# A change to a kernel

A Trainium2 kernel in raw Bass for eight cores. Each change is traced through the code before it is run; then its result is given, and at the end why.

## The inputs

From the reference program:

~~~python
kernel_name = 'mk_sandwich_d1_jaxref_1024_b5df21'
~~~

The reference program's inputs, by name, type and shape, before any split over the cores:

~~~text
L0_attn_x: float32 [4, 4096, 1024]
L0_attn_w_qkv: float32 [3072, 1024]
L0_attn_b_qkv: float32 [3072]
L0_attn_w_out: float32 [1024, 1024]
L0_attn_b_out: float32 [1024]
L0_attn_omega: float32 [2, 16, 64, 32]
L0_attn_quad_nodes: float32 [2]
L0_attn_quad_weights: float32 [2]
L0_ffn_rail_maker: float32 [4, 64, 16, 16]
L0_ffn_rail_up_proj: float32 [4, 64, 64, 16]
L0_ffn_w_cproj: float32 [1024, 16384]
~~~

## The kernel

This version passes the check below. Parts that the changes do not touch are left out, as marked.

~~~python
import numpy as np
from collections import Counter
from contextlib import ExitStack
import concourse.bass as bass
import concourse.mybir as mybir
from concourse.bass_utils import run_bass_kernel_spmd
F32 = mybir.dt.float32
BF16 = mybir.dt.bfloat16
AF = mybir.ActivationFunctionType
ALU = mybir.AluOpType
AP = bass.AP
B, T, DM = 4, 4096, 1024
NOWN = 2048
DB = 8
EPS = 1e-5
E20 = float(np.exp(np.float32(20.0)))
EM20 = float(np.exp(np.float32(-20.0)))
INV_SQRT32 = float(np.float32(1.0) / np.float32(np.sqrt(np.float32(32.0))))
NSCALE = float(2.0 ** 20)
LN_NS_HALF = float(10.0 * np.log(2.0))
NB, NC = 16, 8
NT = 16
NG = 16
STR = [(g, tb) for tb in range(4) for g in range(2)] + [(g, tb) for g in range(2, NG) for tb in range(4)]
NSTR = len(STR)
NA = 6
SEMS = (
    "din", "deye", "dcst", "dcs2", "dwk0", "dwk1", "dwv0", "dwv1", "dwq", "dwo", "drt", "dbf", "dlo",
    "dxl0", "dxl1", "dao0", "dao1", "dai0", "dai1", "dxt0", "dxt1", "dx10", "dx11", "dl3",
    "dwc0", "dwc1", "dlt", "dxr0", "dxr1", "dxr2", "dxr3", "dout",
    "v_sv", "a_sv", "v_ini", "a_hi", "v_lo", "v_cst", "v_st1", "a_rs1", "v_lnx", "p_tx", "v_tx", "a_tx",
    "p_k", "a_zk", "a_sqk", "p_nk", "v_nk", "a_rnk", "p_mk", "v_znk", "a_fk", "v_fk",
    "p_tk", "v_tk", "p_q", "a_zq", "a_sqq", "p_nq", "v_nq", "a_rnq", "p_bq", "v_znq", "p_mq",
    "a_fq", "v_fq", "p_v", "a_v", "p_S", "a_S", "p_ks", "v_ks", "p_x", "v_A", "p_c", "v_ctx",
    "p_tc", "v_tc", "p_o", "a_o", "v_sh", "v_s2", "a_r2", "v_x1", "v_s3", "a_r3", "v_lt",
    "p_tl", "a_tl", "p_rb", "v_rb", "p_ra", "a_ge", "p_cp", "v_oa", "v_sm", "a_rf", "v_nmf",
    "a_ap", "v_fin",
)
HEADS = ((0, 6), (6, 12), (12, 16))
def p_order(b):
    if b < 0:
        return []
    if b == 0:
        return ([("TX", 0, 0), ("TX", 0, 1)] + [("K", 0, i) for i in range(4)]
                + [("TX", 1, 0), ("TX", 1, 1)] + [("K", 1, i) for i in range(4)]
# ... lines 46 to 120 left out
P_USE = [u for b in range(-1, NB + 1) for u in p_order(b)]
F_USE = [u for b in range(NB + 1) for u in f_order(b)]
P_BANK = {u: i % 3 for i, u in enumerate(P_USE)}
F_BANK = {u: i % 2 for i, u in enumerate(F_USE)}
def v_count(b, j):
    if b < 2:
        return 4 * (j // 2) + 2 * b + j % 2 + 1
    return 4 * b + j + 1
def nk_count(b, h):
    return 2 * b + h + 1 if b < NC else NC + b + 1
def build_nc():
    nc = bass.Bass("TRN2", target_bir_lowering=False)
    def dram_in(name, shape):
        return nc.dram_tensor(name, list(shape), F32, kind="ExternalInput")
# ... lines 135 to 145 left out
    wcT = dram_in("wcT", (16384, DM))
# ... lines 147 to 152 left out
    y_out = nc.dram_tensor("y_out", [NOWN, DM], F32, kind="ExternalOutput")
    x1_dr = nc.dram_tensor("x1_dr", [NOWN, DM], F32)
    ao_dr = nc.dram_tensor("ao_dr", [NOWN, DM], F32)
    ln3_dr = nc.dram_tensor("ln3_dr", [4 * 128, DM], BF16)
    es = ExitStack()
    with es:
        def sb(n, shp, dt):
            return es.enter_context(nc.sbuf_tensor(n, list(shp), dt))
# ... lines 161 to 176 left out
        cst_b = sb("cst_b", (128, 3), F32)
        nc.const_aps.register(F32, EPS, cst_b[:, 0:1])
        nc.const_aps.register(F32, LN_NS_HALF, cst_b[:, 2:3])
        st6 = sb("st6", (128, 24), F32)
        mv1 = sb("mv1", (128, 4), F32)
        rs1 = sb("rs1", (128, 4), F32)
        st2 = sb("st2", (128, 12), F32)
        mv2 = sb("mv2", (128, 2 * NT), F32)
        mv3 = sb("mv3", (128, 4), F32)
        rs2 = sb("rs2", (128, 2 * NT), F32)
        rs3 = sb("rs3", (128, 4), F32)
        cm2 = sb("cm2", (128, NT), F32)
        smf = sb("smf", (128, 12), F32)
        rsf = sb("rsf", (128, 12), F32)
        kc_run = sb("kc_run", (128, 8), F32)
        dnm = sb("dnm", (128, 12), F32)
        nrmK = sb("nrmK", (128, 32), F32)
        rnK = sb("rnK", (128, 32), F32)
        es_rmt = ExitStack()
        rmt_bf = es_rmt.enter_context(nc.sbuf_tensor("rmt_bf", [16, 4096], BF16))
        es_rmt.close()
        xt = [sb("xt0", (128, DM), F32), sb("xt1", (128, DM), F32)]
        ai = [sb("ai0", (128, DM), F32), sb("ai1", (128, DM), F32)]
        lnt = [sb("lnt0", (128, DM), BF16), sb("lnt1", (128, DM), BF16)]
        S = {s: es.enter_context(nc.semaphore("sem_" + s)) for s in SEMS}
        with nc.psum_tensor("psS", [128, 512], F32) as psS, \
             nc.psum_tensor("psX", [128, 1024], F32) as psX, \
             nc.psum_tensor("psF0", [128, 512], F32) as psF0, \
             nc.psum_tensor("psF1", [128, 512], F32) as psF1, \
             nc.psum_tensor("psP0", [128, 512], F32) as psP0, \
             nc.psum_tensor("psP1", [128, 512], F32) as psP1, \
             nc.psum_tensor("psP2", [128, 512], F32) as psP2:
            psF, psP = [psF0, psF1], [psP0, psP1, psP2]
        with nc.psum_tensor("ps_below", [128, 5 * 512], F32), \
             nc.psum_tensor("psPt0", [128, 1024], BF16) as psPt0, \
             nc.psum_tensor("psPt1", [128, 1024], BF16) as psPt1, \
             nc.psum_tensor("psPt2", [128, 1024], BF16) as psPt2:
            psPt = [psPt0, psPt1, psPt2]
        psB = es.enter_context(nc.psum_tensor("psB", [128, 2048], F32))
        psZ = es.enter_context(nc.psum_tensor("psZ", [128, 2048], F32))
        es_attn = ExitStack()
        def sba(n, shp, dt):
            return es_attn.enter_context(nc.sbuf_tensor(n, list(shp), dt))
# ... lines 220 to 235 left out
        def sbo(n, shp, dt):
            return es_own.enter_context(nc.sbuf_tensor(n, list(shp), dt))
# ... lines 238 to 251 left out
        with nc.sbuf_tensor("rut_bf", [16, 16384], BF16) as rut_bf:
            pass
        with nc.sbuf_tensor("bvo_f", [1, 2 * DM], F32) as bvo_f, \
             nc.sbuf_tensor("bvo_lo", [1, 2 * DM], BF16) as bvo_lo:
# ... lines 256 to 259 left out
        wcb = [wc0, sb("wc1", (128, 8 * 1024), BF16)]
        l3 += [sb("l3_%d" % i, (128, 4 * 1024), BF16) for i in range(2, 4)]
        hb = [sb("h%d" % i, (128, 8 * 512), BF16) for i in range(3)]
        oacc = sb("oacc", (128, 16 * 1024), F32)
        x1t = [xt[0], ai[0], xt[1], ai[1]]
        def tensor_program(t):
            n = Counter()
            heldP, heldF = {}, {}
            def p_bank(use, freed, count):
                assert P_USE[n["P"]] == use
                n["P"] += 1
                k = P_BANK[use]
                if k in heldP:
                    t.wait_ge(S[heldP[k][0]], heldP[k][1])
                heldP[k] = (freed, count)
                return k
            def f_bank(use, freed, count):
                assert F_USE[n["F"]] == use
                n["F"] += 1
                k = F_BANK[use]
                if k in heldF:
                    t.wait_ge(S[heldF[k][0]], heldF[k][1])
                heldF[k] = (freed, count)
                return psF[k]
            def turn(bank, src):
                for db in range(DB):
                    m = t.transpose(psPt[bank][:, db * 128:(db + 1) * 128],
                                    src[:, db * 128:(db + 1) * 128], eye_bf[:, :])
                return m
            def tx(b, tt):
                freed = ("v_tx", 2 * b + tt + 1) if b <= NC else ("a_tx", 2 * (b - NC - 1) + tt + 1)
                k = p_bank(("TX", b, tt), *freed)
                t.wait_ge(S["v_lnx"], 2 * b + tt + 1)
                turn(k, lnx[tt]).then_inc(S["p_tx"], 1)
            def tk(a, c):
                k = p_bank(("TK", a, c), "v_tk", 2 * (a - NC) + c + 1)
                t.wait_ge(S["v_fk"], 2 * a + 2)
                turn(k, kT[a % 2][:, c * 1024:c * 1024 + 1024]).then_inc(S["p_tk"], 1)
            def tc(a, c):
                k = p_bank(("TC", a, c), "v_tc", 2 * (a - NC) + c + 1)
                t.wait_ge(S["v_ctx"], 6 * (a - NC) + 3 * c + 3)
                turn(k, ctx[c]).then_inc(S["p_tc"], 1)
            def tl(k):
                bank = p_bank(("TL", 0, k), "a_tl", k + 1)
                t.wait_ge(S["v_lt"], k + 1)
                turn(bank, lnt[k % 2]).then_inc(S["p_tl"], 1)
            def proj(k, w, b, i, jj):
                for db in range(DB):
                    c = db * 1024 + (2 * i + jj) * 128
                    m = t.matmul(psP[k][:, jj * 256:(jj + 1) * 256], w[:, c:c + 128],
                                 AP(xT[b % 2], db * 128, [[2048, 128], [1024, 2], [1, 128]]),
                                 start=(db == 0), stop=(db == DB - 1))
                return m
# ... lines 313 to 327 left out
            def proj_q(b, i, jj):
                if jj == 0:
                    p_bank(("Q", b, i), "a_zq", 4 * (b - NC) + i + 1)
                    if b == NC and i == 0:
                        t.wait_ge(S["dwq"], 16)
                m = proj(P_BANK["Q", b, i], wq_bf, b, i, jj)
                if jj:
                    m.then_inc(S["p_q"], 1)
# ... lines 336 to 352 left out
            def norm_k(b, h, halves):
                ps = f_bank(("NK", b, h), "v_nk", nk_count(b, h))
                t.wait_ge(S["a_sqk"], 2 * b + halves[-1] + 1)
                for hf in halves:
                    for tt in range(2):
                        for q in range(4):
                            sc, c = (4 * hf + q) * 256 + tt * 128, 16 * hf + 8 * tt + 2 * q
                            m = t.matmul(ps[:, c:c + 2], sq[:, sc:sc + 128], sel2_bf[:, :],
                                         start=True, stop=True)
                m.then_inc(S["p_nk"], 1)
            def om_k(b, u):
                h, tt = u // 2, u % 2
                ps = f_bank(("MK", b, u), "v_znk", 4 * b + u + 1)
                t.wait_ge(S["a_zk"], 4 * b + 2 * h + 2)
                for q in range(4):
                    jb = 4 * h + q
                    m = t.matmul(ps[:, q * 128:(q + 1) * 128],
                                 zK[:, jb * 256 + tt * 128:jb * 256 + tt * 128 + 128],
                                 omega_bf[:, jb * 128:(jb + 1) * 128], start=True, stop=True)
                m.then_inc(S["p_mk"], 1)
            def norm_q(b):
                ps = f_bank(("NQ", b, 0), "v_nq", b - NC + 1)
                t.wait_ge(S["a_sqq"], 2 * (b - NC) + 2)
                for jb in range(8):
                    g = jb % 4
                    m = t.matmul(ps[32 * g:32 * g + 32, 0:256], selN_bf[:, jb * 32:jb * 32 + 32],
                                 sq[:, jb * 256:(jb + 1) * 256], start=(jb < 4), stop=(jb >= 4),
                                 tile_position=(0, 32 * g), skip_group_check=True)
                m.then_inc(S["p_nq"], 1)
            def spread(ps, rn, i):
                for jj in range(2):
                    jb = 2 * i + jj
                    m = t.matmul(ps[:, jj * 256:(jj + 1) * 256], selT_bf[:, jb * 128:(jb + 1) * 128],
                                 rn[:, :], start=True, stop=True)
                return m
            def spread_q(a, i):
                ps = f_bank(("BQ", a, i), "v_znq", 4 * (a - NC) + i + 1)
                t.wait_ge(S["a_rnq"], a - NC + 1)
                spread(ps, rnQ, i).then_inc(S["p_bq"], 1)
            def om(ps, zn, i):
                for jj in range(2):
                    jb = 2 * i + jj
                    c = (i % 2) * 512 + jj * 256
                    m = t.matmul(ps[:, jj * 256:(jj + 1) * 256], omega_bf[:, jb * 128:(jb + 1) * 128],
                                 zn[:, c:c + 256], start=True, stop=True)
                return m
            def om_q(a, i):
                ps = f_bank(("MQ", a, i), "a_fq", 4 * (a - NC) + i + 1)
                t.wait_ge(S["v_znq"], 4 * (a - NC) + i + 1)
                om(ps, znQ, i).then_inc(S["p_mq"], 1)
# ... lines 403 to 417 left out
            def key_sums(a, c, chunks):
                n["ks"] += 1
                ps = f_bank(("KS", a, c), "v_ks", n["ks"])
                t.wait_ge(S["v_fk"], 2 * a + 2)
                for p in range(8):
                    for cc in chunks:
                        kc = cc * 1024 + p * 128
                        m = t.matmul(ps[:, p:p + 1], kT[a % 2][:, kc:kc + 128], onec[:, :],
                                     start=(cc == chunks[0]), stop=(cc == chunks[-1]))
                m.then_inc(S["p_ks"], 1)
# ... lines 428 to 443 left out
            def context(a, c, g):
                u = 6 * (a - NC) + 3 * c + g
                ps = psP[p_bank(("C", a, 3 * c + g), "v_ctx", u + 1)]
                t.wait_ge(S["v_A"], 4 * (a - NC) + 2 * c + (1 if g == 0 else 2))
                t.wait_ge(S["a_S"], 1 + 2 * (a - NC) + c)
                t.wait_ge(S["v_ks"], NC + 2 * (a - NC) + c)
# ... lines 450 to 475 left out
            def rails_build(r):
                if r:
                    t.wait_ge(S["v_rb"], r)
                else:
                    t.wait_ge(S["drt"], 32)
                for q in range(8):
                    for rg in range(4):
                        fc = (r * 8 + q) * 4 + rg
                        hr = (fc // 32) * 64 + 2 * (fc % 32)
                        m = t.matmul(psX[rg * 32:(rg + 1) * 32, q * 128:(q + 1) * 128],
# ... lines 486 to 488 left out
                                     skip_group_check=True)
                m.then_inc(S["p_rb"], 1)
            t.wait_ge(S["deye"], 16)
            tx(0, 0)
# ... lines 493 to 708 left out
            def rails_batch(k):
# ... lines 710 to 712 left out
                if k:
                    t.wait_ge(S["a_ge"], k)
                if st == 0:
                    t.wait_ge(S["dlt"], 16 * 4)
                t.wait_ge(S["a_tl"], n["tl"])
                for rg in range(4):
                    m = t.matmul(psZ[:, rg * 512:(rg + 1) * 512],
                                 railsM[rg * 32:(rg + 1) * 32, (c0 // 4) * 128:(c0 // 4) * 128 + 128],
                                 AP(l3[tb], rg * 32 * 4096 + ((c0 // 4) % 8) * 128,
                                    [[4096, 32], [1024, 4], [1, 128]]),
                                 start=True, stop=True, tile_position=(rg * 32, 0))
                m.then_inc(S["p_ra"], 1)
                n["ra"] += 1
            def late_tl(k):
                t.wait_ge(S["a_ge"], n["ra"])
                t.wait_ge(S["v_lt"], k + 1)
                turn(0, lnt[k % 2]).then_inc(S["p_tl"], 1)
                n["tl"] = k + 1
            def c_proj(T):
                st, tt = T // 4, T % 4
                grp = STR[st][0]
                if tt == 0:
                    t.wait_ge(S["dwc%d" % (grp % 2)], 16 * (grp // 2 + 1))
                if T >= 2:
                    t.wait_ge(S["v_oa"], T - 1)
                for cc in range(8):
                    if tt == 0 and cc % 4 == 0:
                        t.wait_ge(S["a_ge"], 2 * st + cc // 4 + 1)
                    for oh in range(2):
                        c = (T % 2) * 1024 + oh * 512
                        m = t.matmul(psB[:, c:c + 512],
                                     hb[st % 3][:, cc * 512 + tt * 128:cc * 512 + tt * 128 + 128],
                                     wcb[grp % 2][:, cc * 1024 + oh * 512:cc * 1024 + oh * 512 + 512],
                                     start=(cc == 0), stop=(cc == 7))
                m.then_inc(S["p_cp"], 1)
            t.wait_ge(S["a_o"], 4 * NC)
            t.wait_ge(S["v_A"], 4 * NC)
# ... lines 750 to 763 left out
        def vector_program(v):
            def stats(dst, src, slot):
                v.bn_stats(st6[:, 12 * slot:12 * slot + 6], src[:, 0:512])
                v.bn_stats(st6[:, 12 * slot + 6:12 * slot + 12], src[:, 512:1024])
                v.drain()
                return v.bn_aggr(dst, st6[:, 12 * slot:12 * slot + 12])
            def ln1_stats(b, tt):
                v.wait_ge(S["dxl%d" % tt], 16 * (b + 1))
                stats(mv1[:, 2 * tt:2 * tt + 2], xl[tt], tt).then_inc(S["v_st1"], 1)
            def ln1_apply(b, tt):
                v.wait_ge(S["a_rs1"], b + 1)
                if b:
                    v.wait_ge(S["p_tx"], 2 * (b - 1) + tt + 1)
                v.tensor_scalar(lnx[tt][:, :], xl[tt][:, :], mv1[:, 2 * tt:2 * tt + 1],
                                rs1[:, 2 + tt:3 + tt], op0=ALU.subtract,
                                op1=ALU.mult).then_inc(S["v_lnx"], 1)
            def tx(b, tt):
                v.wait_ge(S["p_tx"], 2 * b + tt + 1)
                if b >= 2:
                    v.wait_ge(S["p_v"], v_count(b - 2, 3))
                v.tensor_copy(xT[b % 2][:, tt * 1024:tt * 1024 + 1024],
                              psPt[P_BANK["TX", b, tt]][:, :]).then_inc(S["v_tx"], 1)
            def tk(a, c):
                v.wait_ge(S["p_tk"], 2 * (a - NC) + c + 1)
                if a > NC:
                    v.wait_ge(S["p_x"], 4 * (a - NC))
                v.tensor_copy(kf[:, c * 1024:c * 1024 + 1024],
                              psPt[P_BANK["TK", a, c]][:, :]).then_inc(S["v_tk"], 1)
            def tc(a, c):
                v.wait_ge(S["p_tc"], 2 * (a - NC) + c + 1)
                if a > NC:
                    v.wait_ge(S["p_o"], 4 * (a - 1 - NC) + 2 * c + 2)
                v.tensor_copy(ctxT[c][:, :], psPt[P_BANK["TC", a, c]][:, :]).then_inc(S["v_tc"], 1)
            def norm_k(b, h, halves):
                c = slice(16 * halves[0], 16 * halves[-1] + 16)
                v.wait_ge(S["p_nk"], nk_count(b, h))
                v.tensor_scalar(nrmK[:, c], psF[F_BANK["NK", b, h]][:, c],
                                1e-24, NSCALE, op0=ALU.max, op1=ALU.mult).then_inc(S["v_nk"], 1)
            def norm_q(b):
                v.wait_ge(S["p_nq"], b - NC + 1)
                v.tensor_scalar(nrmQ[:, :], psF[F_BANK["NQ", b, 0]][:, 0:256], 1e-24, NSCALE,
                                op0=ALU.max, op1=ALU.mult).then_inc(S["v_nq"], 1)
            def zn_k(b, u):
                h, tt = u // 2, u % 2
                v.wait_ge(S["p_mk"], 4 * b + u + 1)
                if tt == 0:
                    v.wait_ge(S["a_rnk"], nk_count(b, h))
                    if b or h:
                        v.wait_ge(S["a_fk"], 2 * b + h)
                v.tensor_tensor(AP(pk, tt * 512, [[1024, 128], [64, 8], [1, 64]]),
                                AP(psF[F_BANK["MK", b, u]], 0, [[512, 128], [64, 8], [1, 64]]),
                                AP(rnK, 16 * h + 8 * tt, [[32, 128], [1, 8], [0, 64]]),
                                op=ALU.mult).then_inc(S["v_znk"], 1)
            def zn_q(a, i):
                u = 4 * (a - NC) + i
                v.wait_ge(S["p_bq"], u + 1)
                if u >= 2:
                    v.wait_ge(S["p_mq"], u - 1)
                v.tensor_tensor(znQ[:, (i % 2) * 512:(i % 2) * 512 + 512], zQ[:, i * 512:i * 512 + 512],
                                psF[F_BANK["BQ", a, i]][:, :], op=ALU.mult).then_inc(S["v_znq"], 1)
            def feat_k(b, h):
                v.wait_ge(S["a_fk"], 2 * b + h + 1)
                if h == 0 and b >= 2:
                    v.wait_ge(S["p_S"], 2 * (b - 1))
                    v.wait_ge(S["p_ks"], b - 1 if b - 2 < NC else NC + 2 * (b - 1 - NC))
                v.tensor_scalar(eK[:, :], eK[:, :], E20, EM20, op0=ALU.min, op1=ALU.max)
                v.drain()
                v.tensor_tensor(AP(kT[b % 2], h * 512, [[2048, 128], [1024, 2], [1, 512]]),
                                AP(sK, 0, [[1024, 128], [512, 2], [1, 512]]),
                                AP(eK, 0, [[1024, 128], [512, 2], [1, 512]]),
                                op=ALU.mult).then_inc(S["v_fk"], 1)
            def feat_q(a, i):
                v.wait_ge(S["a_fq"], 4 * (a - NC) + i + 1)
                if a > NC and i == 0:
                    v.wait_ge(S["p_c"], 6 * (a - NC))
                e = eQ[:, (i % 2) * 512:(i % 2) * 512 + 512]
                s = sQ[:, (i % 2) * 512:(i % 2) * 512 + 512]
                v.tensor_scalar(e, e, E20, EM20, op0=ALU.min, op1=ALU.max)
                v.drain()
                v.tensor_tensor(qf[:, i * 512:i * 512 + 512], s, e,
                                op=ALU.mult).then_inc(S["v_fq"], 1)
            def key_sums(a, c, k):
                v.wait_ge(S["p_ks"], k)
                v.tensor_tensor(kc_run[:, :], kc_run[:, :], psF[F_BANK["KS", a, c]][:, 0:8], op=ALU.add)
                v.drain()
                v.tensor_copy(AP(S_sb, 64, [[1056, 64], [132, 8]]), kc_run[0:64, :])
                v.tensor_copy(AP(S_sb, 64 * 1056 + 130, [[1056, 64], [132, 8]]),
                              kc_run[64:128, :]).then_inc(S["v_ks"], 1)
            def mask(a, c, h):
                k = 4 * (a - NC) + 2 * c + h
                v.wait_ge(S["p_x"], k + 1)
                if k >= 2:
                    v.wait_ge(S["p_c"], 6 * (a - NC) + 3 * (c - 1) + (2 if h == 0 else 3))
                v.tensor_tensor(AP(Am, h * 1024, [[2048, 128], [128, 8], [1, 128]]),
                                AP(psX, 0, [[1024, 128], [128, 8], [1, 128]]),
                                AP(tri_bf, 0, [[128, 128], [0, 8], [1, 128]]),
                                op=ALU.mult).then_inc(S["v_A"], 1)
            def context(a, c, g):
                u = 6 * (a - NC) + 3 * c + g
# ... lines 863 to 872 left out
                v.tensor_tensor(AP(ctx[c], h0 * 64, [[DM, 128], [64, nh], [1, 64]]),
                                AP(ps, 0, [[512, 128], [65, nh], [1, 64]]),
                                AP(dnm, 6, [[12, 128], [1, nh], [0, 64]]),
                                op=ALU.mult).then_inc(S["v_ctx"], 1)
            def o_stats(a, j):
                hh, oh = 4 * (a - NC) + j, j % 2
                k = hh // 2
                v.wait_ge(S["a_o"], hh + 1)
                if oh == 0 and k:
                    v.drain()
                v.bn_stats(st2[:, 6 * oh:6 * oh + 6], ao[oh][:, :]).then_inc(S["v_sh"], 1)
                if oh:
                    v.drain()
                    v.bn_aggr(mv2[:, 2 * k:2 * k + 2], st2[:, 0:12]).then_inc(S["v_s2"], 1)
            def out_resid(k):
                r = k % 2
                v.wait_ge(S["a_r2"], k + 1)
                v.wait_ge(S["dai%d" % r], 16 * (k // 2 + 1))
                v.wait_ge(S["dxt%d" % r], 16 * (k // 2 + 1))
                v.scalar_tensor_tensor(xt[r][:, :], ai[r][:, :], rs2[:, NT + k:NT + k + 1], xt[r][:, :],
                                       op0=ALU.mult, op1=ALU.add).then_inc(S["v_x1"], 1)
                v.tensor_tensor(cm2[:, k:k + 1], mv2[:, 2 * k:2 * k + 1], rs2[:, NT + k:NT + k + 1],
                                op=ALU.mult)
            def out_stats(k):
                v.drain()
                stats(mv3[:, 2 * (k % 2):2 * (k % 2) + 2], xt[k % 2], k % 2).then_inc(S["v_s3"], 1)
            def out_norm(k):
                tt = k % 2
                v.wait_ge(S["a_r3"], k + 1)
                if k >= 2:
                    v.wait_ge(S["p_tl"], k - 1)
                v.tensor_scalar(lnt[tt][:, :], xt[k % 2][:, :], mv3[:, 2 * tt:2 * tt + 1],
                                rs3[:, 2 + tt:3 + tt], op0=ALU.subtract,
                                op1=ALU.mult).then_inc(S["v_lt"], 1)
            def rails_build(r):
                v.wait_ge(S["p_rb"], r + 1)
                v.tensor_tensor(AP(railsM, r * 1024, [[4096, 128], [128, 8], [1, 128]]),
                                AP(psX, 0, [[1024, 128], [128, 8], [1, 128]]),
                                AP(diagmask_bf, 0, [[128, 128], [0, 8], [1, 128]]),
                                op=ALU.mult).then_inc(S["v_rb"], 1)
            v.memset(small_f[:, 0:12], 1.0)
            v.memset(cst_b[:, 0:1], EPS)
# ... lines 915 to 936 left out
            v.tensor_tensor(bvo_lo[:, :], bvo_f[:, :], biasrows[0:1, :],
                            op=ALU.subtract).then_inc(S["v_lo"], 1)
            ln1_apply(1, 0)
            ln1_apply(1, 1)
# ... lines 941 to 943 left out
            v.tensor_scalar(svecs[:, 9:12], svecs[:, 6:9], cscale_sb[:, 0:1], None,
                            op0=ALU.mult).then_inc(S["v_cst"], 1)
            norm_k(0, 0, (0,))
            zn_k(0, 0)
# ... lines 948 to 1098 left out
            out_norm(6)
            out_norm(7)
            def add_x1(tile, h0, h1):
                r = tile % 4
                c = tile * 1024
                v.wait_ge(S["a_ap"], tile + 1 if tile < NT - 1 else tile + h0 // 512 + 1)
                v.wait_ge(S["dxr%d" % r], 16 * (tile // 4 + 1))
                v.tensor_tensor(oacc[:, c + h0:c + h1], oacc[:, c + h0:c + h1], x1t[r][:, h0:h1],
                                op=ALU.add).then_inc(S["v_fin"], 1)
            def last_bias(tile):
                r = tile % 4
                v.wait_ge(S["a_rf"], tile + 1)
                v.scalar_tensor_tensor(rsf[:, 8 + r:9 + r], smf[:, 4 + r:5 + r], rsf[:, 4 + r:5 + r],
                                       cm2[:, tile:tile + 1], op0=ALU.mult,
                                       op1=ALU.subtract).then_inc(S["v_nmf"], 1)
            for T in range(NSTR * 4):
                grp, tb = STR[T // 4]
                tile = 4 * tb + T % 4
                acc = oacc[:, tile * 1024:(tile + 1) * 1024]
                part = psB[:, (T % 2) * 1024:(T % 2) * 1024 + 1024]
                if grp == NG - 1:
                    r = tile % 4
                    if tile >= 1:
                        last_bias(tile - 1)
                    v.wait_ge(S["p_cp"], T + 1)
                    v.scalar_tensor_tensor(acc, acc, 1.0, part, op0=ALU.mult, op1=ALU.add,
                                           accum_out=smf[:, r:r + 1]).then_inc(S["v_oa"], 1)
                    v.drain()
                    v.tensor_scalar(smf[:, 4 + r:5 + r], smf[:, r:r + 1], -1.0 / DM, None,
                                    op0=ALU.mult).then_inc(S["v_sm"], 1)
                    if tile >= 1:
                        add_x1(tile - 1, 0, 1024)
                    continue
                v.wait_ge(S["p_cp"], T + 1)
                if grp == 0:
                    if T == 0:
                        v.wait_ge(S["dao0"], 16 * NT)
                        v.wait_ge(S["dao1"], 16 * NT)
                    v.tensor_copy(acc, part).then_inc(S["v_oa"], 1)
                else:
                    v.tensor_tensor(acc, acc, part, op=ALU.add).then_inc(S["v_oa"], 1)
                k = NA + 2 + 2 * (T // 4)
                if T % 4 == 0 and NA + 2 < k <= NT:
                    out_norm(k - 2)
                    out_norm(k - 1)
                if k < NT:
                    if T % 4 == 1:
                        out_resid(k)
                    elif T % 4 == 2:
                        out_stats(k)
                        out_resid(k + 1)
# ... lines 1150 to 1154 left out
        def scalar_program(a_):
            a = a_
            def rstd(ready, count, var, tmp, out, done, eps=EPS):
                a.wait_ge(S[ready], count)
                a.activation(tmp, var, AF.Ln, bias=EPS)
                a.drain()
                a.activation(out, tmp, AF.Exp, scale=-0.5).then_inc(S[done], 1)
            def ln1_rstd(b):
                rstd("v_st1", 2 * b + 2, AP(mv1, 1, [[4, 128], [2, 2]]), rs1[:, 0:2], rs1[:, 2:4], "a_rs1")
            def evict(z, ps, i, col):
                for jj in range(2):
                    c = i * 512 + jj * 256
                    m = a.activation(z[:, c:c + 256], ps[:, jj * 256:jj * 256 + 256], AF.Identity,
                                     bias=bqkv_sb[:, col + 2 * i + jj:col + 1 + 2 * i + jj])
                return m
            def tx(b, tt):
                a.wait_ge(S["p_tx"], 2 * b + tt + 1)
                a.wait_ge(S["p_q" if b - 2 >= NC else "p_v"], 4 * (b - 2 - NC) + 4 if b - 2 >= NC else 4 * (b - 2) + 4)
                a.copy(xT[b % 2][:, tt * 1024:tt * 1024 + 1024],
                       psPt[P_BANK["TX", b, tt]][:, :]).then_inc(S["a_tx"], 1)
            def evict_k(b, i):
                a.wait_ge(S["p_k"], 4 * b + i + 1)
                if b:
                    a.wait_ge(S["p_mk"], 4 * (b - 1) + 2 * (i // 2) + 2)
                evict(zK, psP[P_BANK["K", b, i]], i, 8).then_inc(S["a_zk"], 1)
            def evict_q(b, i):
                a.wait_ge(S["p_q"], 4 * (b - NC) + i + 1)
                if b > NC:
                    a.wait_ge(S["v_znq"], 4 * (b - NC - 1) + i + 1)
                evict(zQ, psP[P_BANK["Q", b, i]], i, 0).then_inc(S["a_zq"], 1)
            def square_k(b, j):
                a.drain()
                if b > NC:
                    a.wait_ge(S["p_nq"], b - NC)
                elif b:
                    a.wait_ge(S["p_nk"], nk_count(b - 1, j))
                a.activation(sq[:, j * 1024:j * 1024 + 1024], zK[:, j * 1024:j * 1024 + 1024],
                             AF.Square).then_inc(S["a_sqk"], 1)
            def square_q(b, j):
                a.drain()
                a.wait_ge(S["p_nk"], nk_count(b, 0))
                a.activation(sq[:, j * 1024:j * 1024 + 1024], zQ[:, j * 1024:j * 1024 + 1024],
                             AF.Square).then_inc(S["a_sqq"], 1)
            def inv_k(b, h, halves):
                c = slice(16 * halves[0], 16 * halves[-1] + 16)
                a.wait_ge(S["v_nk"], nk_count(b, h))
                a.activation(nrmK[:, c], nrmK[:, c], AF.Ln)
                a.drain()
                a.activation(rnK[:, c], nrmK[:, c], AF.Exp, scale=-0.5,
                             bias=cst_b[:, 2:3]).then_inc(S["a_rnk"], 1)
            def inv_q(b):
                a.wait_ge(S["v_nq"], b - NC + 1)
                a.activation(nrmQ[:, :], nrmQ[:, :], AF.Ln)
                a.drain()
                a.activation(rnQ[:, :], nrmQ[:, :], AF.Exp, scale=-0.5,
                             bias=cst_b[:, 2:3]).then_inc(S["a_rnq"], 1)
            def feat_k(b, h):
                a.wait_ge(S["v_znk"], 4 * b + 2 * h + 2)
                if b or h:
                    a.wait_ge(S["v_fk"], 2 * b + h)
                w = 9 if b < NC else 6
                for r in range(2):
                    e, q, x = (AP(y, 32 * r, [[1024, 128], [64, 16], [1, 32]]) for y in (eK, sK, pk))
                    a.activation(e, x, AF.Exp, bias=svecs[:, 4 + r:5 + r], scale=svecs[:, 1 + r:2 + r])
                    m = a.activation(q, x, AF.Square, scale=svecs[:, w + 1 + r:w + 2 + r])
                m.then_inc(S["a_fk"], 1)
            def feat_q(q, i):
                u = 4 * (q - NC) + i
                r = slice((i % 2) * 512, (i % 2) * 512 + 512)
                a.wait_ge(S["p_mq"], u + 1)
                if u >= 2:
                    a.wait_ge(S["v_fq"], u - 1)
                ps = psF[F_BANK["MQ", q, i]]
                a.activation(eQ[:, r], ps[:, :], AF.Exp, bias=svecs[:, 3:4], scale=svecs[:, 0:1])
                a.activation(sQ[:, r], ps[:, :], AF.Square,
                             scale=svecs[:, 6:7]).then_inc(S["a_fq"], 1)
            def evict_v(b, j):
                oh, tt = j // 2, j % 2
                a.wait_ge(S["p_v"], v_count(b, j))
                a.copy(AP(va[b % 2], tt * 1056 + oh * 528, [[2 * 1056, 128], [66, 8], [1, 64]]),
                       AP(psP[P_BANK["V", b, j]], 0, [[512, 128], [64, 8], [1, 64]])
                       ).then_inc(S["a_v"], 1)
            def state(count):
                a.wait_ge(S["p_S"], count)
                a.copy(AP(S_sb, 0, [[1056, 64], [132, 8], [1, 64]]),
                       AP(psS, 0, [[512, 64], [64, 8], [1, 64]]))
                a.copy(AP(S_sb, 64 * 1056 + 66, [[1056, 64], [132, 8], [1, 64]]),
                       AP(psS, 64 * 512, [[512, 64], [64, 8], [1, 64]])).then_inc(S["a_S"], 1)
            def evict_o(q, j):
                hh, oh = 4 * (q - NC) + j, j % 2
                a.wait_ge(S["p_o"], hh + 1)
                if hh >= 2:
                    a.wait_ge(S["v_sh"], hh - 1)
                    a.wait_ge(S["dao%d" % oh], 16 * (hh // 2))
                a.copy(ao[oh][:, :], psP[P_BANK["O", q, j]][:, :]).then_inc(S["a_o"], 1)
            def rstd2(k):
                rstd("v_s2", k + 1, mv2[:, 2 * k + 1:2 * k + 2], rs2[:, k:k + 1],
                     rs2[:, NT + k:NT + k + 1], "a_r2")
            def rstd3(k):
                tt = k % 2
                rstd("v_s3", k + 1, mv3[:, 2 * tt + 1:2 * tt + 2], rs3[:, tt:tt + 1],
                     rs3[:, 2 + tt:3 + tt], "a_r3")
            def rstd3_two(k):
                a.wait_ge(S["v_s3"], k + 2)
                a.activation(rs3[:, 0:2], AP(mv3, 1, [[4, 128], [2, 2]]), AF.Ln, bias=EPS)
                a.drain()
                a.activation(rs3[:, 2:4], rs3[:, 0:2], AF.Exp, scale=-0.5).then_inc(S["a_r3"], 2)
            def tl(k):
                a.wait_ge(S["p_tl"], k + 1)
                if k < 4:
                    if k:
                        a.wait_ge(S["dl3"], 16 * k)
                    a.copy(stg[:, :], psPt[P_BANK["TL", 0, k]][:, :]).then_inc(S["a_tl"], 1)
                else:
                    bank = P_BANK["TL", 0, k] if k < NA else 0
                    if k == 4:
                        a.wait_ge(S["p_v"], 4 * NB)
                    a.copy(l3[k // 4][:, (k % 4) * 1024:(k % 4) * 1024 + 1024],
                           psPt[bank][:, :]).then_inc(S["a_tl"], 1)
            def gelu(k):
                st, b = k // 2, k % 2
                a.wait_ge(S["p_ra"], k + 1)
                if st >= 3:
                    a.wait_ge(S["p_cp"], 4 * (st - 2))
                a.activation(hb[st % 3][:, b * 2048:b * 2048 + 1024], psZ[:, 0:1024], AF.Gelu)
                a.activation(hb[st % 3][:, b * 2048 + 1024:(b + 1) * 2048], psZ[:, 1024:2048],
                             AF.Gelu).then_inc(S["a_ge"], 1)
            a.wait_ge(S["v_ini"], 1)
            a.activation(small_f[:, 9:12], small_f[:, 0:3], AF.Ln)
            ln1_rstd(0)
            a.wait_ge(S["dbf"], 16)
            a.copy(biasrows[0:1, :], bvo_f[:, :]).then_inc(S["a_hi"], 1)
            ln1_rstd(1)
            evict_k(0, 0)
# ... lines 1289 to 1296 left out
            a.activation(small_f[:, 0:3], small_f[:, 3:6], AF.Exp,
                         scale=0.25).then_inc(S["a_sv"], 1)
            evict_k(0, 2)
            evict_k(0, 3)
# ... lines 1301 to 1409 left out
            evict_o(q, 0)
            evict_o(q, 1)
            rstd2(2 * (q - NC))
            rstd3_two(6)
            evict_o(q, 2)
            evict_o(q, 3)
            rstd2(NT - 1)
            gelu(0)
            gelu(1)
            def last_rstd(tile):
                r = tile % 4
                a.wait_ge(S["v_sm"], tile + 1)
                a.activation(lnt[tile % 2][:, :], oacc[:, tile * 1024:(tile + 1) * 1024], AF.Square,
                             bias=smf[:, 4 + r:5 + r], accum_out=smf[:, 8 + r:9 + r])
                a.drain()
                a.activation(rsf[:, r:r + 1], smf[:, 8 + r:9 + r], AF.Ln, bias=EPS, scale=1.0 / DM)
                a.drain()
                a.activation(rsf[:, 4 + r:5 + r], rsf[:, r:r + 1], AF.Exp,
                             scale=-0.5).then_inc(S["a_rf"], 1)
            def last_apply(tile, h0, h1):
                r = tile % 4
                acc = oacc[:, tile * 1024 + h0:tile * 1024 + h1]
                a.wait_ge(S["v_nmf"], tile + 1)
                a.activation(acc, acc, AF.Identity, bias=rsf[:, 8 + r:9 + r],
                             scale=rsf[:, 4 + r:5 + r]).then_inc(S["a_ap"], 1)
            for T in range(NSTR * 4):
                if T % 2 == 0 and T // 2 + 2 < 2 * NSTR:
                    gelu(T // 2 + 2)
                if T % 2 and T < 2 * (NT - NA):
                    tl(NA + T // 2)
                if T % 4 == 3 and NA + 2 + T // 2 < NT:
                    rstd3_two(NA + 2 + 2 * (T // 4))
                if T >= NSTR * 4 - NT:
                    tile = T % 16
                    if tile >= 1:
                        last_apply(tile - 1, 0, 1024)
                    last_rstd(tile)
            last_apply(NT - 1, 0, 512)
            last_apply(NT - 1, 512, 1024)
        def tok(dr, k):
            return AP(dr, k * 128 * DM, [[DM, 128], [1, DM]])
        def sync_program(s):
            for tt in range(2):
                s.dma_start(xl[tt][:, :], tok(x_carry, tt)).then_inc(S["dxl%d" % tt], 16)
            for sbuf, dr in ((qnw_sb, qnw_col), (bqkv_sb, bqkv_c), (cscale_sb, cscale)):
                s.dma_start(sbuf[:, :], dr[:, :]).then_inc(S["din"], 16)
            def x_load(b, tt):
                if b:
                    s.wait_ge(S["v_lnx"], 2 * (b - 1) + tt + 1)
                src = tok(x_carry, 2 * b + tt) if b < NC else tok(x_own, 2 * (b - NC) + tt)
                s.dma_start(xl[tt][:, :], src).then_inc(S["dxl%d" % tt], 16)
            def spill(a, j):
                hh, oh = 4 * (a - NC) + j, j % 2
                s.wait_ge(S["a_o"], hh + 1)
                s.dma_start(AP(ao_dr, (hh // 2) * 128 * DM + oh * 512, [[DM, 128], [1, 512]]),
                            ao[oh][:, :]).then_inc(S["dao%d" % oh], 16)
# ... lines 1466 to 1484 left out
            for k in range(4):
                s.dma_start(l3[0][:, k * 1024:k * 1024 + 1024], tok(ln3_dr, k)).then_inc(S["dlt"], 16)
            for j in range(4):
                spill(NB - 1, j)
# ... lines 1489 to 1493 left out
            for k in range(NT):
                s.wait_ge(S["v_fin"], k + 1)
                if k == NT - 1:
                    s.dma_start(AP(y_out, k * 128 * DM, [[DM, 128], [1, 512]]),
                                oacc[:, k * 1024:k * 1024 + 512]).then_inc(S["dout"], 16)
                    s.wait_ge(S["v_fin"], k + 2)
                    s.dma_start(AP(y_out, k * 128 * DM + 512, [[DM, 128], [1, 512]]),
                                oacc[:, k * 1024 + 512:k * 1024 + 1024]).then_inc(S["dout"], 16)
                    continue
                s.dma_start(tok(y_out, k), oacc[:, k * 1024:(k + 1) * 1024]).then_inc(S["dout"], 16)
                if k + 4 < NT:
                    s.dma_start(x1t[k % 4][:, :], tok(x1_dr, k + 4)).then_inc(S["dxr%d" % (k % 4)], 16)
            s.wait_ge(S["dout"], 16 * (NT + 1))
        def gpsimd_program(g):
            def wpart(w, col, db0, ndb):
                return (AP(w, db0 * 1024, [[DB * 1024, 128], [1024, ndb], [1, 1024]]),
                        AP(wqkvT, db0 * 128 * 3072 + col, [[3072, 128], [128 * 3072, ndb], [1, 1024]]))
# ... lines 1511 to 1524 left out
            g.wait_ge(S["dlo"], 16)
            g.dma_start(rmt_bf[:, :], rmt[:, :]).then_inc(S["drt"], 16)
            g.dma_start(rut_bf[:, :], rut[:, :]).then_inc(S["drt"], 16)
            dst, src = wpart(wq_bf, 0, 0, 8)
            g.dma_start(dst, src).then_inc(S["dwq"], 16)
            g.dma_start(AP(wout_bf, 0, [[DB * 1024, 128], [1024, 8], [1, 1024]]),
                        AP(woutT, 0, [[1024, 128], [128 * 1024, 8], [1, 1024]])
                        ).then_inc(S["dwo"], 16)
            def wc_load(grp):
                g.dma_start(AP(wcb[grp % 2], 0, [[8 * 1024, 128], [1024, 8], [1, 1024]]),
                            AP(wcT, grp * 1024 * 1024, [[1024, 128], [128 * 1024, 8], [1, 1024]])
                            ).then_inc(S["dwc%d" % (grp % 2)], 16)
            def tile_in(k):
                r = k % 2
                if k >= 2:
                    g.wait_ge(S["v_x1"], k - 1)
                g.wait_ge(S["dao0"], 16 * (k + 1))
                g.wait_ge(S["dao1"], 16 * (k + 1))
                g.dma_start(ai[r][:, :], tok(ao_dr, k)).then_inc(S["dai%d" % r], 16)
                if k >= 2:
                    g.wait_ge(S["dx1%d" % r], 16 * (k // 2))
                    g.wait_ge(S["v_lt"], k - 1)
                g.dma_start(xt[r][:, :], tok(x_own, k)).then_inc(S["dxt%d" % r], 16)
            def tile_out(k):
                g.wait_ge(S["v_x1"], k + 1)
                g.dma_start(tok(x1_dr, k), xt[k % 2][:, :]).then_inc(S["dx1%d" % (k % 2)], 16)
            def turned_out(k):
                g.wait_ge(S["a_tl"], k + 1)
                g.dma_start(tok(ln3_dr, k), stg[:, :]).then_inc(S["dl3"], 16)
            g.wait_ge(S["v_rb"], 4)
            tile_in(0)
            tile_in(1)
# ... lines 1557 to 1573 left out
            for grp in range(2, NG):
                g.wait_ge(S["p_cp"], 4 * (STR.index((grp - 2, 3)) + 1))
                wc_load(grp)
        with nc.Block() as blk:
# ... lines 1578 to 1583 left out
_NC_CACHE = {}
def _get_nc():
    if "nc" not in _NC_CACHE:
        _NC_CACHE["nc"] = build_nc()
    return _NC_CACHE["nc"]
# ... lines 1589 to 1614 left out
    wcT = np.ascontiguousarray(np.asarray(L0_ffn_w_cproj, np.float32).T)
# ... lines 1616 to 1665 left out
~~~

## The check

Each version is built for the chip and then run in the instruction-level simulator with its race detector on. The run must end, and the outputs must be finite and agree with the reference within bounds. A version can fail by a data race, a semaphore race, a deadlock, NaN or inf, wrong values, a read of memory that it has not written, or a refusal by the build. The simulator fills memory that was never written with NaN and refuses most reads of bytes that still belong to an earlier tile.

## Change 1, to the kernel above

~~~diff
--- before.py
+++ after.py
@@ -21,19 +21,22 @@
 NB, NC = 16, 8
 NT = 16
 NG = 16
-STR = [(g, tb) for tb in range(4) for g in range(2)] + [(g, tb) for g in range(2, NG) for tb in range(4)]
+STR = ([(g, tb) for tb in range(4) for g in range(2)]
+       + [(g, tb) for g in range(2, NG - 2) for tb in range(4)]
+       + [(g, tb) for tb in range(4) for g in range(NG - 2, NG)])
 NSTR = len(STR)
+LAST = NSTR - 1
 NA = 6
 SEMS = (
     "din", "deye", "dcst", "dcs2", "dwk0", "dwk1", "dwv0", "dwv1", "dwq", "dwo", "drt", "dbf", "dlo",
     "dxl0", "dxl1", "dao0", "dao1", "dai0", "dai1", "dxt0", "dxt1", "dx10", "dx11", "dl3",
-    "dwc0", "dwc1", "dlt", "dxr0", "dxr1", "dxr2", "dxr3", "dout",
+    "dwc00", "dwc01", "dwc10", "dwc11", "dlt", "dxr0", "dxr1", "dxr2", "dxr3", "dout",
     "v_sv", "a_sv", "v_ini", "a_hi", "v_lo", "v_cst", "v_st1", "a_rs1", "v_lnx", "p_tx", "v_tx", "a_tx",
     "p_k", "a_zk", "a_sqk", "p_nk", "v_nk", "a_rnk", "p_mk", "v_znk", "a_fk", "v_fk",
     "p_tk", "v_tk", "p_q", "a_zq", "a_sqq", "p_nq", "v_nq", "a_rnq", "p_bq", "v_znq", "p_mq",
     "a_fq", "v_fq", "p_v", "a_v", "p_S", "a_S", "p_ks", "v_ks", "p_x", "v_A", "p_c", "v_ctx",
     "p_tc", "v_tc", "p_o", "a_o", "v_sh", "v_s2", "a_r2", "v_x1", "v_s3", "a_r3", "v_lt",
-    "p_tl", "a_tl", "p_rb", "v_rb", "p_ra", "a_ge", "p_cp", "v_oa", "v_sm", "a_rf", "v_nmf",
+    "p_tl", "a_tl", "p_rb", "v_rb", "p_ra", "a_g1", "a_ge", "p_cp", "v_oa", "v_sf", "v_sm", "a_rf", "v_nmf",
     "a_ap", "v_fin",
 )
 HEADS = ((0, 6), (6, 12), (12, 16))
@@ -186,6 +189,7 @@
         rs2 = sb("rs2", (128, 2 * NT), F32)
         rs3 = sb("rs3", (128, 4), F32)
         cm2 = sb("cm2", (128, NT), F32)
+        mvf = sb("mvf", (128, 8), F32)
         smf = sb("smf", (128, 12), F32)
         rsf = sb("rsf", (128, 12), F32)
         kc_run = sb("kc_run", (128, 8), F32)
@@ -724,19 +728,18 @@
                 m.then_inc(S["p_ra"], 1)
                 n["ra"] += 1
             def late_tl(k):
-                t.wait_ge(S["a_ge"], n["ra"])
+                t.wait_ge(S["a_g1"], n["ra"])
                 t.wait_ge(S["v_lt"], k + 1)
                 turn(0, lnt[k % 2]).then_inc(S["p_tl"], 1)
                 n["tl"] = k + 1
             def c_proj(T):
                 st, tt = T // 4, T % 4
                 grp = STR[st][0]
-                if tt == 0:
-                    t.wait_ge(S["dwc%d" % (grp % 2)], 16 * (grp // 2 + 1))
                 if T >= 2:
                     t.wait_ge(S["v_oa"], T - 1)
                 for cc in range(8):
                     if tt == 0 and cc % 4 == 0:
+                        t.wait_ge(S["dwc%d%d" % (grp % 2, cc // 4)], 16 * (grp // 2 + 1))
                         t.wait_ge(S["a_ge"], 2 * st + cc // 4 + 1)
                     for oh in range(2):
                         c = (T % 2) * 1024 + oh * 512
@@ -1105,9 +1108,20 @@
                 v.wait_ge(S["dxr%d" % r], 16 * (tile // 4 + 1))
                 v.tensor_tensor(oacc[:, c + h0:c + h1], oacc[:, c + h0:c + h1], x1t[r][:, h0:h1],
                                 op=ALU.add).then_inc(S["v_fin"], 1)
+            def last_stats(tile):
+                r = tile % 4
+                v.drain()
+                stats(mvf[:, 2 * r:2 * r + 2], oacc[:, tile * 1024:(tile + 1) * 1024],
+                      tile % 2).then_inc(S["v_sf"], 1)
+            def last_bias4(tb):
+                v.wait_ge(S["a_rf"], tb + 1)
+                v.tensor_tensor(smf[:, 0:4], AP(mvf, 0, [[8, 128], [2, 4]]), rsf[:, 4:8], op=ALU.mult)
+                v.drain()
+                v.scalar_tensor_tensor(rsf[:, 8:12], smf[:, 0:4], -1.0, cm2[:, 4 * tb:4 * tb + 4],
+                                       op0=ALU.mult, op1=ALU.subtract).then_inc(S["v_nmf"], 4)
             def last_bias(tile):
                 r = tile % 4
-                v.wait_ge(S["a_rf"], tile + 1)
+                v.wait_ge(S["a_rf"], 3 + r + 1)
                 v.scalar_tensor_tensor(rsf[:, 8 + r:9 + r], smf[:, 4 + r:5 + r], rsf[:, 4 + r:5 + r],
                                        cm2[:, tile:tile + 1], op0=ALU.mult,
                                        op1=ALU.subtract).then_inc(S["v_nmf"], 1)
@@ -1116,9 +1130,9 @@
                 tile = 4 * tb + T % 4
                 acc = oacc[:, tile * 1024:(tile + 1) * 1024]
                 part = psB[:, (T % 2) * 1024:(T % 2) * 1024 + 1024]
-                if grp == NG - 1:
+                if T // 4 == LAST:
                     r = tile % 4
-                    if tile >= 1:
+                    if r:
                         last_bias(tile - 1)
                     v.wait_ge(S["p_cp"], T + 1)
                     v.scalar_tensor_tensor(acc, acc, 1.0, part, op0=ALU.mult, op1=ALU.add,
@@ -1126,8 +1140,7 @@
                     v.drain()
                     v.tensor_scalar(smf[:, 4 + r:5 + r], smf[:, r:r + 1], -1.0 / DM, None,
                                     op0=ALU.mult).then_inc(S["v_sm"], 1)
-                    if tile >= 1:
-                        add_x1(tile - 1, 0, 1024)
+                    add_x1(tile - 1, 0, 1024)
                     continue
                 v.wait_ge(S["p_cp"], T + 1)
                 if grp == 0:
@@ -1137,6 +1150,15 @@
                     v.tensor_copy(acc, part).then_inc(S["v_oa"], 1)
                 else:
                     v.tensor_tensor(acc, acc, part, op=ALU.add).then_inc(S["v_oa"], 1)
+                if grp == NG - 1:
+                    last_stats(tile)
+                    if T % 4 == 0 and tb:
+                        add_x1(tile - 1, 0, 1024)
+                if grp == NG - 2 and tb:
+                    if T % 4 == 0:
+                        last_bias4(tb - 1)
+                    else:
+                        add_x1(tile - 5, 0, 1024)
                 k = NA + 2 + 2 * (T // 4)
                 if T % 4 == 0 and NA + 2 < k <= NT:
                     out_norm(k - 2)
@@ -1276,7 +1298,7 @@
                 a.wait_ge(S["p_ra"], k + 1)
                 if st >= 3:
                     a.wait_ge(S["p_cp"], 4 * (st - 2))
-                a.activation(hb[st % 3][:, b * 2048:b * 2048 + 1024], psZ[:, 0:1024], AF.Gelu)
+                a.activation(hb[st % 3][:, b * 2048:b * 2048 + 1024], psZ[:, 0:1024], AF.Gelu).then_inc(S["a_g1"], 1)
                 a.activation(hb[st % 3][:, b * 2048 + 1024:(b + 1) * 2048], psZ[:, 1024:2048],
                              AF.Gelu).then_inc(S["a_ge"], 1)
             a.wait_ge(S["v_ini"], 1)
@@ -1416,9 +1438,14 @@
             rstd2(NT - 1)
             gelu(0)
             gelu(1)
+            def last_rstd4(tb):
+                a.wait_ge(S["v_sf"], 4 * tb + 4)
+                a.activation(rsf[:, 0:4], AP(mvf, 1, [[8, 128], [2, 4]]), AF.Ln, bias=EPS)
+                a.drain()
+                a.activation(rsf[:, 4:8], rsf[:, 0:4], AF.Exp, scale=-0.5).then_inc(S["a_rf"], 1)
             def last_rstd(tile):
                 r = tile % 4
-                a.wait_ge(S["v_sm"], tile + 1)
+                a.wait_ge(S["v_sm"], r + 1)
                 a.activation(lnt[tile % 2][:, :], oacc[:, tile * 1024:(tile + 1) * 1024], AF.Square,
                              bias=smf[:, 4 + r:5 + r], accum_out=smf[:, 8 + r:9 + r])
                 a.drain()
@@ -1439,9 +1466,14 @@
                     tl(NA + T // 2)
                 if T % 4 == 3 and NA + 2 + T // 2 < NT:
                     rstd3_two(NA + 2 + 2 * (T // 4))
-                if T >= NSTR * 4 - NT:
-                    tile = T % 16
-                    if tile >= 1:
+                grp, tb = STR[T // 4]
+                if grp == NG - 2 and tb:
+                    if T % 4 == 0:
+                        last_rstd4(tb - 1)
+                    last_apply(4 * tb - 4 + T % 4, 0, 1024)
+                if T // 4 == LAST:
+                    tile = 4 * tb + T % 4
+                    if T % 4:
                         last_apply(tile - 1, 0, 1024)
                     last_rstd(tile)
             last_apply(NT - 1, 0, 512)
@@ -1531,9 +1563,11 @@
                         AP(woutT, 0, [[1024, 128], [128 * 1024, 8], [1, 1024]])
                         ).then_inc(S["dwo"], 16)
             def wc_load(grp):
-                g.dma_start(AP(wcb[grp % 2], 0, [[8 * 1024, 128], [1024, 8], [1, 1024]]),
-                            AP(wcT, grp * 1024 * 1024, [[1024, 128], [128 * 1024, 8], [1, 1024]])
-                            ).then_inc(S["dwc%d" % (grp % 2)], 16)
+                for h in range(2):
+                    g.dma_start(AP(wcb[grp % 2], h * 4096, [[8 * 1024, 128], [1024, 4], [1, 1024]]),
+                                AP(wcT, (2 * grp + h) * 512 * 1024,
+                                   [[1024, 128], [128 * 1024, 4], [1, 1024]])
+                                ).then_inc(S["dwc%d%d" % (grp % 2, h)], 16)
             def tile_in(k):
                 r = k % 2
                 if k >= 2:
~~~

### Trace

1. Hunks in order.
- `STR`: order of (group, tb) stages; `LAST = 63`.
- `SEMS`: `dwc0/1` become `dwc00..dwc11`; `a_g1`, `v_sf` are new.
- `mvf`: (128, 8) F32, 32 bytes per partition.
- `late_tl`: waits on `a_g1` instead of `a_ge`; touches psPt0.
- `c_proj`: the weight wait is split by half (`cc // 4`).
- `last_stats`, `last_bias4`: new DVE work on st6, mvf, smf, rsf, cm2. `last_bias` waits at `3 + r + 1`.
- DVE loop: `LAST` branch, `last_stats`, `last_bias4`, `add_x1` placement.
- `gelu`: first half increments `a_g1`.
- ACT: `last_rstd4`, `last_rstd` waits at `r + 1`, new placement of `last_apply`.
- `wc_load`: two DMAs of four blocks each.

2. Stage order. Indices 0 to 7 are groups 0/1, 8 to 55 are groups 2 to 13 with tb inner, 56 to 63 are (14,0),(15,0),(14,1),(15,1),...,(14,3),(15,3). NSTR = 64. Each tile tb gets groups 0 to 15 once, and group 15 comes last for every tb, so a tile is complete after stage (15,tb). `STR[63]` = (15,3), hence `T // 4 == LAST` covers tiles 12 to 15 only.

3. Weights. Does a load overwrite a group still in use? `STR.index((grp - 2, 3))`: group 14 waits for index 51, p_cp 208; group 15 for index 55, p_cp 224. Both parities are finished by then. Group 2 waits for index 6 ((0,3)), p_cp 28, and group 3 for index 7, p_cp 32. Group 14 is first used at T = 224 and has its buffer from 208, so no cycle.
Groups 14 and 15 stay resident in wcb[0] and wcb[1] while stages 56 to 63 alternate; no later load exists.
Addresses: half h goes to column h*4096, rows (2*grp+h)*512 + 128*n + p, which matches the old block 4h+n. The wait at cc = 0 is `dwc{par}0`, at cc = 4 `dwc{par}1`, each 16*(grp//2+1): group 15 gives 128, after eight loads of 16. One semaphore serves one half of one buffer, and its next DMA is issued only after PE consumed the last, so partial counts of two loads cannot mix. The first two loads are in left-out gpsimd lines.

4. `late_tl`. psPt0 follows a five-bank tensor, so it is bank 5. psB takes banks 0 to 3 and psZ 4 to 7; bank 5 is psZ[:, 512:1024]. Could the transpose collide with the second Gelu? The first activation reads psZ 0:1024 (banks 4 and 5) and carries `a_g1`; the second reads banks 6 and 7. The Trainium skill's PSUM page makes collision a matter of bank and quadrant, so bank 5 is free after `a_g1`. Each gelu(k) increments `a_g1` once, hence `n["ra"]` is the right count. The next `rails_batch` still waits `a_ge` k and `a_tl` n["tl"], which covers both the second half and the copy out of bank 5.

5. `last_stats` at (15,tb), tb 0 to 2. The accumulation into acc precedes `v.drain()`, then two bn_stats, drain, bn_aggr into mvf[2r:2r+2]. Slots alternate by tile%2; each call starts with a drain, so slot reuse two tiles later is after the earlier aggregate. `out_stats`, the other user of st6, runs only while k < 16, far earlier. v_sf reaches 4, 8, 12.

6. Statistics chain, tb = 1, T = 232 (stage 58, (14,1)). ACT: gelu, then `last_rstd4(0)` waits v_sf 4, which DVE posted at the end of stage 57. Ln reads mvf columns 1,3,5,7 via `AP(mvf, 1, [[8,128],[2,4]])`, drain, Exp to rsf 4:8, a_rf = 1. DVE: add, then `last_bias4(0)` waits a_rf 1, multiplies means by rstd, drains, writes rsf 8:12 = -mean*rstd - cm2, v_nmf = 4. This equals the old formula. `last_apply(0)` waits v_nmf 1, and later ones 2, 3, 4. For tb = 3: a_rf 3, v_nmf 12, apply tiles 8 to 11.
All values come from one engine each, so no foreign increment can meet these waits.

7. add_x1. At (14,1): T%4 = 1,2,3 gives tile-5 = 0,1,2, waiting a_ap 1,2,3; ACT issued those applies at T%4 = 0,1,2. At (15,1), T%4 = 0, tile 4, `add_x1(3)` waits a_ap 4, posted at T%4 = 3 of the stage before. Then 4..6, 7, 8..10; at T = 252 tile 12 adds tile 11 with a_ap 12; T = 253 to 255 add 12 to 14. v_fin therefore follows tile order, as sync's `v_fin >= k + 1` assumes. x1t reload for k+4 follows v_fin k+1, and `dxr` 16*(tile//4+1) matches. The initial four loads are left out.

8. Can waits close into a ring? DVE posts v_oa before `last_bias4` and `add_x1`, so PE's c_proj(T+2) is not held by them. At T = 232 ACT's `last_apply(0)` needs DVE at 232, which needs p_cp 233; c_proj(232) needs a_ge 118, i.e. gelu(117), issued on ACT at T = 230, before the wait. gelu(118) at T = 232 needs p_cp 4*57 = 228, already past. `add_x1` at 233 needs the apply from ACT iteration 232. At T = 234 gelu(119) comes first on ACT; its rails need a_ge 119, which gelu(118) supplied. The PE loop's exact interleave is left out, but ACT runs two batches ahead and no printed wait points back.

9. Reuse of small tensors. mvf at (15,1) is rewritten after `last_bias4(0)` on DVE, which itself waited a_rf after ACT's Ln; drains separate the DVE read. rsf 0:8 at `last_rstd4(1)` is rewritten by ACT after it waited v_nmf (DVE's read of 4:8 finished) in the applies. Its own applies' reads of 4:8 finished too: DVE waited a_ap 4 before the v_sf values up to 8 that `last_rstd4(1)` needs. rsf 8:12 is rewritten by `last_bias4(1)` at (14,2), after a_ap 4 was waited at T = 236. smf 0:4, read by `last_bias4(2)` at T = 248, is rewritten from T = 252; v_nmf, apply and a_ap order that.

10. Final stage. `last_rstd(12)` waits v_sm 1, a_rf becomes 4, `last_bias(12)` waits 3+0+1 = 4, v_nmf 13, `last_apply(12)` waits 13. Tile 15: v_sm 4, a_rf 7, v_nmf 16. Does rsf column 4 still have a reader when `last_rstd(12)` writes it? `last_apply(8)` was confirmed by a_ap 9 on DVE at T = 249, before v_sm at 252. The tail calls are partly left out; tile 15's a_ap counts 16 and 17 are unchanged.

11. Operands and space. Every new DVE and ACT operand is SBUF F32 starting at partition 0, so both DVE inputs begin in one quadrant. The form of the `accum_out` calls is unchanged. The added 32 bytes are small; the SBUF total cannot be formed. Increment by 4 on v_nmf is from one instruction, like the 2 in `rstd3_two`; waits are thresholds.

12. Weighing. No fault appeared. The riskiest access is the transpose into bank 5 while the second Gelu still runs, closed by `a_g1` sitting on the only activation reading banks 4 and 5. Next is rsf reuse across engines, closed by a_ap in `add_x1`. The remaining doubt lies in left-out lines that might still name `dwc0`, and in the hidden PE loop. The forecast is that it passes.

Verdict before the run: it passes the check (chance of passing: 88 in 100).

### Result

The version passed the check. It also gave the right result on a Trainium2 chip.

## Why change 1 passed

A near version deadlocked:

~~~text
DeadlockException: Deadlock detected!
simulate(): machine quiescent with 5 timeline(s) still parked — deadlock:
  Core 0: ACT waits for DVE, DVE waits for ACT.
  Core 0: ACT is stuck at I-16436 (EventSemaphore, just before kernel.py:1447): sem_v_sm (Sem200) is 1 and must be >= 13. DVE I-14337 (TensorScalarPtr, kernel.py:1141) would add 1, but comes 5 instructions after I-14332, where DVE is stuck; 2 more instructions would add to it. What has yet to be added would bring it only to 4.
[cut]
~~~

From that version to this one:

~~~diff
--- before.py
+++ after.py
@@ -1153,4 +1153,6 @@
                 if grp == NG - 1:
                     last_stats(tile)
+                    if T % 4 == 0 and tb:
+                        add_x1(tile - 1, 0, 1024)
                 if grp == NG - 2 and tb:
                     if T % 4 == 0:
@@ -1444,5 +1446,5 @@
             def last_rstd(tile):
                 r = tile % 4
-                a.wait_ge(S["v_sm"], tile + 1)
+                a.wait_ge(S["v_sm"], r + 1)
                 a.activation(lnt[tile % 2][:, :], oacc[:, tile * 1024:(tile + 1) * 1024], AF.Square,
                              bias=smf[:, 4 + r:5 + r], accum_out=smf[:, 8 + r:9 + r])
~~~

The new tail is the most breakable place, because two schemes share its semaphores: tiles 0 to 11 take statistics per group of four, and tiles 12 to 15 keep the per-tile path. `v_sm` is now incremented only inside `if T // 4 == LAST`, four times in all. The wait must count within that stage: `a.wait_ge(S["v_sm"], r + 1)`, 1 to 4.

The near version kept `tile + 1`, which for tile 12 is 13. Its message names this: sem_v_sm "is 1 and must be >= 13", and what remains "would bring it only to 4". DVE is likely held in `last_bias(12)` on `a_rf` 4, which that ACT step would give: its next `v_sm` increment comes 5 instructions after the one it is stuck at.

The other hunk closes a second gap. Without `add_x1(tile - 1, 0, 1024)` at the first tile of (15,1) and (15,2), tiles 3 and 7 never get x1, and `v_fin` ends at 15 instead of 17. The stores' last waits, 16 and 17, would then hang (not run apart from the first fault).

The deciding rule comes from the code and the message: a wait must not exceed all the increments its semaphore can receive. The remaining waits recount: `a_rf` 3 + 4 = 7, `v_nmf` 12 + 4 = 16, `a_ap` 17.

The trace in hindsight. The forecast was right. Steps 7 and 10 decided it: `add_x1(3)` at T = 236, and v_sm 1 for tile 12, are exactly where the near version differs; its run stopped at the second.

Step 12 is false in "the only activation reading banks 4 and 5": ACT's `tl` also copies `psPt[bank]` with bank 0, which is bank 5. The printed `t.wait_ge(S["a_tl"], n["tl"])` in `rails_batch` orders that copy before the next psZ write. Step 5 is false in calling `out_stats` "the other user of st6": `ln1_stats` also calls `stats`, which writes st6, but it belongs to the first layer norm and its last call comes earlier still. Step 9 is too wide in "the v_sf values up to 8": `last_stats(4)` posts v_sf 5 before `add_x1(3)` waits a_ap 4, and only 6 to 8 follow that wait; `last_rstd4(1)` waits for 8, so the order holds. The other recounted numbers hold.

Steps 3, 4, 7, 8 and 10 touched left-out lines: the first weight loads, part of `rails_batch`, the initial four x1t loads, the PE loop order, the tail calls. The pass settles them for the simulator, and the chip run gave the right result.

To carry over. When a change moves some tiles off a per-tile path, recount each semaphore's total increments against every wait left on that path, and check that every tile still gets its final add.
